# A change to a kernel

A Trainium2 kernel in raw Bass. Each change is traced through the code before it is run; then its result is given, and at the end why.

## The inputs

From the reference program:

~~~python
kernel_name = 'mk_macaron_d2_jaxref_r4_4a4f8f'
~~~

The reference program's inputs, by name, type and shape:

~~~text
L0_attn_x: float32 [8, 512, 256]
L0_attn_Wq: float32 [256, 256]
L0_attn_bq: float32 [256]
L0_attn_Wk: float32 [256, 256]
L0_attn_bk: float32 [256]
L0_attn_Wv: float32 [256, 256]
L0_attn_bv: float32 [256]
L0_attn_Wo: float32 [256, 256]
L0_attn_bo: float32 [256]
L0_attn_gamma: float32 [256]
L0_attn_beta: float32 [256]
L0_ffn_w_freq_real: float32 [256, 256]
L0_ffn_w_freq_imag: float32 [256, 256]
L0_ffn_bias: float32 [256]
L1_attn_w_in: float32 [256, 1024]
L1_attn_conv_w: float32 [512, 1, 4]
L1_attn_conv_b: float32 [512]
L1_attn_w_xproj: float32 [512, 32]
L1_attn_w_dt: float32 [512, 512]
L1_attn_b_dt: float32 [512]
L1_attn_A_log: float32 [512, 16]
L1_attn_D: float32 [512]
L1_attn_w_out: float32 [512, 256]
L1_attn_ln_g: float32 [256]
L1_attn_ln_b: float32 [256]
L1_ffn_gate_w: float32 [8, 256]
L1_ffn_gate_b: float32 [8]
L1_ffn_w0: float32 [8, 512, 256]
L1_ffn_b0: float32 [8, 512]
L1_ffn_w1: float32 [8, 512, 256]
L1_ffn_b1: float32 [8, 512]
L1_ffn_w2: float32 [8, 256, 512]
L1_ffn_b2: float32 [8, 256]
~~~

## The kernel

This version passes the check below. Parts that the changes do not touch are left out, as marked.

~~~python
from contextlib import ExitStack
import numpy as np
import concourse.bass as bass
# ... lines 4 to 9 stand in the diff
P = 128
NB, S, D = 8, 512, 256
TT = S // P
DC = D // P
H, DH = 16, 16
HG = 4
NG = H // HG
DI, NS, KC = 512, 16, 4
IC = DI // P
# ... lines 19 to 27 stand in the diff
    nc.all_engine_barrier(sems_to_clear=range(numbers[0], numbers[-1] + 1))
def linker(engine, sem):
    count = [0]
    def link(instruction):
        count[0] += 1
        instruction.then_inc(sem, 1)
        engine.wait_ge(sem, count[0])
# ... lines 35 to 60 stand in the diff
            last = nc.tensor.transpose(banks[c][:, q * P:(q + 1) * P], src[:, q, c * P:(c + 1) * P], ident[:, :])
        last.then_inc(done, 1)
def pe_project_tokens(nc, banks, lhs_t, weights, chunks, done):
    for q in range(TT):
# ... lines 65 to 67 left out
        if q % 2:
            last.then_inc(done, 1)
def mixer_matrix(nc, cos_d, sin_d, ncos_d, wr_d, wi_d, mix_d):
    with ExitStack() as ctx:
        sb = lambda n, s, t: ctx.enter_context(nc.sbuf_tensor(n, s, t))
        pb = lambda n: ctx.enter_context(nc.psum_tensor(n, [P, DC, D], F32))
# ... lines 74 to 77 left out
        with nc.Block() as block:
            @block.sync
            def _(sp):
                for dst, src in ((cos, cos_d), (sin, sin_d), (ncos, ncos_d), (wr, wr_d), (wi, wi_d)):
                    sp.dma_start(dst[:, :, :], src.rearrange("(c p) n -> p c n", p=P)).then_inc(t["mix_loaded"], 16)
                sp.wait_ge(t["mix_copied"], 1)
                sp.dma_start(mix_d.rearrange("(c p) n -> p c n", p=P), mix[:, :, :]).then_inc(t["mix_stored"], 16)
                sp.wait_ge(t["mix_stored"], 16)
            @block.tensor
            def _(pe):
# ... lines 88 to 103 left out
            def _(dve):
                for i, (dst, src) in enumerate(((pt, pt_ps), (nqt, nqt_ps))):
                    dve.wait_ge(t["parts_done"], i + 1)
                    nc.vector.tensor_copy(dst[:, :, :], src[:, :, :]).then_inc(t["parts_copied"], 1)
                dve.wait_ge(t["mix_done"], 1)
                nc.vector.tensor_scalar(mix[:, :, :], mix_ps[:, :, :], 0.5 / D, None, ALU.mult).then_inc(t["mix_copied"], 1)
        end_turn(nc, t)
def attention_stage(nc, x_d, x_out_d, w, tag="att"):
    with ExitStack() as ctx:
        sb = lambda n, s, t: ctx.enter_context(nc.sbuf_tensor(f"{tag}_{n}", s, t))
        pb = lambda n, s: ctx.enter_context(nc.psum_tensor(f"{tag}_{n}", s, F32))
        ident = sb("ident", [P, P], F32)
        pos = sb("pos", [P, TT, D], F32)
        mix, wq, wk, wv, wo = [sb(n, [P, DC, D], F32) for n in ("mix", "wq", "wk", "wv", "wo")]
        rows = {n: sb(n, [P, D], F32) for n in ("half_bias", "bv", "bo", "gamma", "beta")}
        bqc, bkc = sb("bqc", [P, DC], F32), sb("bkc", [P, DC], F32)
        ln = ln_buffers(sb)
        x0, xn, x0b, x1, h, hb, x1b, x2, x2b, o_tok = [
            sb(n, [P, TT, D], F32) for n in ("x0", "xn", "x0b", "x1", "h", "hb", "x1b", "x2", "x2b", "o_tok")]
        x_t = sb("x_t", [P, DC, S], F32)
# ... lines 124 to 139 left out
        setup = semaphores(nc, ctx, ["a_loaded", "pool_filled", "dve_filled"])
        loads = [(ident[:, :], w["ident"]), (pos[:, :, :], token_major(w["pos"]))]
# ... lines 142 to 146 left out
        with nc.Block() as block:
            @block.sync
            def _(sp):
                for dst, src in loads:
                    sp.dma_start(dst, src).then_inc(setup["a_loaded"], 16)
                sp.wait_ge(setup["a_loaded"], 16 * len(loads))
            @block.gpsimd
            def _(pool):
# ... lines 155 to 157 left out
                nc.gpsimd.memset(v_aug[:, :, :, 16:17], 1.0).then_inc(setup["pool_filled"], 1)
                pool.wait_ge(setup["pool_filled"], 3)
            @block.vector
            def _(dve):
                nc.vector.memset(k_st[96:98, :, :], 1.0).then_inc(setup["dve_filled"], 1)
                dve.wait_ge(setup["a_loaded"], 16 * len(loads))
                nc.vector.tensor_scalar(rows["half_bias"][:, :], rows["half_bias"][:, :], 0.5, None,
                                        ALU.mult).then_inc(setup["dve_filled"], 1)
        end_turn(nc, setup)
        t = semaphores(nc, ctx, ["x_loaded", "x_stored", "dve_step", "act_step", "pool_step", "var_ready", "rstd_ready",
# ... lines 168 to 174 stand in the diff
        q_piece, k_piece = (0, 0, 1, 1, 0, 2), (0, 1, 0, 1, 2, 0)
        with nc.Fori(0, NB) as b:
            with nc.Block() as block:
                @block.sync
                def _(sp):
                    sp.dma_start(x0[:, :, :], token_major(x_d[bass.ds(b * S, S), :])).then_inc(t["x_loaded"], 16)
                    ready = (t["hi_ready"], t["mid_ready"], t["lo_ready"])
                    for part in range(3):
                        sp.wait_ge(ready[part], 2)
# ... lines 184 to 196 left out
                def _(pool):
# ... lines 198 to 208 left out
                def _(act):
# ... lines 210 to 215 left out
                    for i in range(2 * DC):
                        act.wait_ge(t["qk_done"], i + 1)
                        bias = (bqc if i < DC else bkc)[:, i % DC:i % DC + 1]
# ... lines 219 to 252 left out
                    nc.vector.tensor_tensor(h[:, :, :], h[:, :, :], pos[:, :, :], ALU.add).then_inc(t["norm_ready"], 1)
# ... lines 254 to 404 left out
def mamba_stage(nc, x_d, x_out_d, w, tag="mamba"):
    with ExitStack() as ctx:
        sb = lambda n, s, t: ctx.enter_context(nc.sbuf_tensor(f"{tag}_{n}", s, t))
        pb = lambda n, s: ctx.enter_context(nc.psum_tensor(f"{tag}_{n}", s, F32))
        ident = sb("ident", [P, P], F32)
# ... lines 410 to 415 left out
        ln = ln_buffers(sb)
        x0, xm, xs, out = [sb(n, [P, TT, D], F32) for n in ("m_x0", "m_xm", "m_xs", "m_out")]
        x_t = sb("m_xt", [P, DC, S], F32)
# ... lines 419 to 426 left out
        setup = semaphores(nc, ctx, ["m_loaded", "pool_filled", "dve_filled", "act_filled"])
        loads = [(ident[:, :], w["ident"]), (pick[:, :, :], w["pick"]),
# ... lines 429 to 435 left out
        with nc.Block() as block:
            @block.sync
            def _(sp):
                for dst, src in loads:
                    sp.dma_start(dst, src).then_inc(setup["m_loaded"], 16)
                sp.wait_ge(setup["m_loaded"], 16 * len(loads))
            @block.gpsimd
            def _(pool):
                nc.gpsimd.memset(ln["neghalf"][:, :], -0.5).then_inc(setup["pool_filled"], 1)
                nc.gpsimd.memset(xpad[:, :, 0:KC - 1], 0.0).then_inc(setup["pool_filled"], 1)
                nc.gpsimd.memset(decay[:, :, :, 0:1], 0.0).then_inc(setup["pool_filled"], 1)
            @block.scalar
            def _(act):
                act.wait_ge(setup["m_loaded"], 16 * len(loads))
                nc.scalar.activation(a_neg[:, :, :], a_neg[:, :, :], ACT.Exp).then_inc(setup["act_filled"], 1)
            @block.vector
            def _(dve):
                dve.wait_ge(setup["act_filled"], 1)
                nc.vector.tensor_scalar(a_neg[:, :, :], a_neg[:, :, :], -1.0, None, ALU.mult).then_inc(setup["dve_filled"], 1)
        end_turn(nc, setup)
# ... lines 456 to 462 stand in the diff
            return one.rearrange("p (a s) -> p a s", a=1).broadcast_to([P, IC, S])
        def flat(x):
            return x.rearrange("p c s -> p (c s)")
        with nc.Fori(0, NB) as b:
            with nc.Block() as block:
                @block.sync
                def _(sp):
                    sp.dma_start(x0[:, :, :], token_major(x_d[bass.ds(b * S, S), :])).then_inc(t["x_loaded"], 16)
                    sp.wait_ge(t["out_ready"], 1)
                    sp.dma_start(token_major(x_out_d[bass.ds(b * S, S), :]), out[:, :, :]).then_inc(t["x_stored"], 16)
                    sp.wait_ge(t["x_stored"], 16)
                @block.gpsimd
                def _(pool):
# ... lines 476 to 487 left out
                def _(act):
# ... lines 489 to 528 left out
                    nc.vector.tensor_tensor(out[:, :, :], out[:, :, :], row(ln_b), ALU.add).then_inc(t["norm_ready"], 1)
# ... lines 530 to 571 left out
                    nc.vector.tensor_tensor(flat(yv[:, :, :]), flat(yv[:, :, :]), flat(zs[:, :, :]), ALU.mult).then_inc(t["y_ready"], 1)
# ... lines 573 to 579 left out
                def _(pe):
# ... lines 581 to 607 left out
                    for n in range(NS):
                        pe.wait_ge(t["read_ready"], n + 1)
                        if n + 2 < NS:
                            spread(n + 2)
                        for i in range(IC):
                            last = nc.tensor.matmul(banks["ya"][i], ident[:, :], read[:, n % 2, i, :], start=(n == 0), stop=(n == NS - 1))
                        last.then_inc(t["sum_done"], 1)
# ... lines 615 to 791 stand in the diff
    ang = 2 * np.pi * idx / D
    pos = np.arange(S, dtype=np.float32)[:, None]
    div = np.exp(np.arange(0, D, 2, dtype=np.float32) * np.float32(-np.log(10000.0) / D))
    pe = np.zeros((S, D), np.float32)
# ... lines 796 to 800 left out
    for part in range(3):
        pick[32 * part + np.arange(2 * NS), np.arange(2 * NS)] = 1.0
    pick = pick.astype(mybir.dt.np(BF16))
    out = {
# ... lines 805 to 812 left out
        "w_in": f("L1_attn_w_in"), "w_dt": f("L1_attn_w_dt"), "w_out": f("L1_attn_w_out"),
        "w_xproj3": np.concatenate([f("L1_attn_w_xproj")] * 3, axis=1),
        "ln_g": f("L1_attn_ln_g"), "ln_b": f("L1_attn_ln_b"),
        "conv_w": f("L1_attn_conv_w").reshape(IC, P, KC).transpose(1, 0, 2),
# ... lines 817 to 837 stand in the diff
    arrays = {"in_" + k: v for k, v in lay_out(**inputs).items()}
    arrays["in_x"] = np.ascontiguousarray(np.asarray(inputs["L0_attn_x"]).reshape(NB * S, D))
    nc = bacc.Bacc("TRN2", target_bir_lowering=False, num_devices=1)
    w = {k[3:]: nc.dram_tensor(k, a.shape, mybir.dt.from_np(a.dtype), kind="ExternalInput").ap() for k, a in arrays.items()}
    out_d = nc.dram_tensor("out_rows", (NB * S, D), F32, kind="ExternalOutput").ap()
# ... lines 843 to 845 left out
~~~

## The check

Each version is built for the chip and then run in the instruction-level simulator with its race detector on. The run must end, and the outputs must be finite and agree with the reference within bounds. A version can fail by a data race, a semaphore race, a deadlock, NaN or inf, wrong values, a read of memory that it has not written, or a refusal by the build. The simulator fills memory that was never written with NaN and refuses most reads of bytes that still belong to an earlier tile. The race detector takes semaphore waits and drains, with what follows from them, as order. Queue order serves between TensorE's matmuls and transposes, except in the row-tile case below; on another engine it does not order a compute instruction's write after an earlier compute instruction's read, whatever the distance. It also counts as data races, when nothing orders them, two engines on one PSUM bank and 32-partition quadrant, reads included; two matmuls from different row tiles of one tiling mode into one bank and quadrant; and two Pool instructions in which different Q7 cores both read or both write the same 16 partitions, the cores being counted from each operand's start partition. A wait on an engine's compute instruction covers its earlier compute instructions. Most reads of SBUF or PSUM bytes last written under another tensor's name are refused, padding included.

## Change 1, to the kernel above

~~~diff
--- before.py
+++ after.py
@@ -4,6 +4,7 @@
 from concourse import mybir
 F32 = mybir.dt.float32
 BF16 = mybir.dt.bfloat16
+I32 = mybir.dt.int32
 ALU = mybir.AluOpType
 ACT = mybir.ActivationFunctionType
 AX = mybir.AxisListType
@@ -19,9 +20,18 @@
 E, HID = 8, 512
 HC = HID // P
 EPS = 1e-5
+NT = NB * TT
+NTILE = 72
+TILES = 12
+FIRST_SEMAPHORE = 100
+SOFTWARE = 5
 NPIECE = 6
-def semaphores(nc, ctx, names):
-    return {n: ctx.enter_context(nc.semaphore(n)) for n in names}
+def semaphores(nc, ctx, names, after=None):
+    first = max(s.num for s in after.values()) + 1 if after else FIRST_SEMAPHORE + 2 * SOFTWARE
+    return {n: ctx.enter_context(nc.semaphore(n, num=first + i)) for i, n in enumerate(names)}
+def software_semaphores(nc, ctx, use):
+    names = ["sent", *(f"row_loaded{i}" for i in range(SOFTWARE - 1))]
+    return {n: ctx.enter_context(nc.semaphore(n, num=FIRST_SEMAPHORE + use * SOFTWARE + i)) for i, n in enumerate(names)}
 def end_turn(nc, sems):
     numbers = sorted(s.num for s in sems.values())
     assert numbers == list(range(numbers[0], numbers[-1] + 1))
@@ -35,26 +45,26 @@
     return link
 def token_major(dram_rows):
     return dram_rows.rearrange("(q p) d -> p q d", p=P)
-def dve_layernorm(nc, dve, link, src, dst, ln, var_ready, rstd_ready, turn):
-    for q in range(TT):
+def dve_layernorm(nc, dve, link, src, dst, ln, var_ready, rstd_ready, turn, tiles=TT):
+    for q in range(tiles):
         last = nc.vector.bn_stats(ln["stats"][:, q, :], src[:, q, :])
     link(last)
-    for q in range(TT):
+    for q in range(tiles):
         last = nc.vector.bn_aggr(ln["mv"][:, q, :], ln["stats"][:, q, :])
     link(last)
     nc.vector.tensor_scalar(ln["vareps"][:, :], ln["mv"][:, :, 1], EPS, None, ALU.add).then_inc(var_ready, 1)
     dve.wait_ge(rstd_ready, turn)
-    for q in range(TT):
+    for q in range(tiles):
         last = nc.vector.tensor_scalar(dst[:, q, :], src[:, q, :], ln["mv"][:, q, 0:1],
                                        ln["rstd"][:, q:q + 1], ALU.subtract, ALU.mult)
     return last
 def pool_rstd(nc, pool, ln, var_ready, rstd_ready, turn):
     pool.wait_ge(var_ready, turn)
     nc.gpsimd.tensor_tensor(ln["rstd"][:, :], ln["vareps"][:, :], ln["neghalf"][:, :], ALU.pow).then_inc(rstd_ready, 1)
-def ln_buffers(sb):
-    return {"stats": sb("ln_stats", [P, TT, 6], F32), "mv": sb("ln_mv", [P, TT, 2], F32),
-            "vareps": sb("ln_vareps", [P, TT], F32), "rstd": sb("ln_rstd", [P, TT], F32),
-            "neghalf": sb("ln_neghalf", [P, TT], F32)}
+def ln_buffers(sb, tiles=TT):
+    return {"stats": sb("ln_stats", [P, tiles, 6], F32), "mv": sb("ln_mv", [P, tiles, 2], F32),
+            "vareps": sb("ln_vareps", [P, tiles], F32), "rstd": sb("ln_rstd", [P, tiles], F32),
+            "neghalf": sb("ln_neghalf", [P, tiles], F32)}
 def pe_transpose_tokens(nc, banks, src, ident, done):
     for c in range(DC):
         for q in range(TT):
@@ -168,7 +178,7 @@
                            "biased", "norm_ready", "tr_done", "xt_ready", "tok_done", "tok_used",
                            "qk_done", "q_in", "k_in", "hi_ready", "mid_ready", "lo_ready", "stacked",
                            "v_done", "v_ready", "sc_done", "sc_used", "negmax_ready", "nmt_done", "nm_ready", *(f"nm_placed{g}" for g in range(NG)),
-                           "st_done", "probs_ready", "pv_done", "ot_ready", "otr_done", "o_ready"])
+                           "st_done", "probs_ready", "pv_done", "ot_ready", "otr_done", "o_ready"], after=setup)
         nm_placed = [t["nm_placed0"], t["nm_placed1"], t["nm_placed2"], t["nm_placed3"]]
         def bc(row):
             return row[:, :].rearrange("p (a d) -> p a d", a=1).broadcast_to([P, TT, D])
@@ -456,7 +466,7 @@
         t = semaphores(nc, ctx, ["x_loaded", "x_stored", "dve_step", "act_step", "var_ready", "rstd_ready", "norm_ready", "sum_ready",
                            "tr_done", "xt_ready", "in_done", "in_used", "conv_ready", "xb_ready", "xd_done", "bc_ready",
                            "dt_done", "u_ready", "abs_ready", "ln_ready", "dtx_ready", "b_done", "c_done", "b_ready",
-                           "decay_ready", "drive_ready", "scan_done", "read_ready", "sum_done", "y_ready", "tok_done", "out_ready"])
+                           "decay_ready", "drive_ready", "scan_done", "read_ready", "sum_done", "y_ready", "tok_done", "out_ready"], after=setup)
         def row(r):
             return r[:, :].rearrange("p (a d) -> p a d", a=1).broadcast_to([P, TT, D])
         def over_blocks(one):
@@ -615,177 +625,361 @@
                     pe.wait_ge(t["y_ready"], 1)
                     pe_project_tokens(nc, banks["b"], yv, w_out, IC, t["tok_done"])
             end_turn(nc, t)
-def dense_moe_stage(nc, x_d, x_out_d, w, tag="moe"):
+def moe_stage(nc, x_d, x_out_d, w, slots_d, expert_out_d, use=0, tag="moe"):
     with ExitStack() as ctx:
         sb = lambda n, s, t: ctx.enter_context(nc.sbuf_tensor(f"{tag}_{n}", s, t))
-        pb = lambda n, s: ctx.enter_context(nc.psum_tensor(f"{tag}_{n}", s, F32))
         ident = sb("ident", [P, P], F32)
-        w0, w1 = sb("w0", [P, DC, E, HID], F32), sb("w1", [P, DC, E, HID], F32)
-        w2 = sb("w2", [P, HC, E, D], F32)
-        b0, b1 = sb("b0", [P, E, HC], F32), sb("b1", [P, E, HC], F32)
-        b2 = sb("b2", [E, D], F32)
-        gate_w, gate_b = sb("gate_w", [P, DC, E], F32), sb("gate_b", [P, E], F32)
-        lower = sb("lower", [P, E, E], F32)
-        ln = ln_buffers(sb)
-        x0, xn, acc = [sb(n, [P, TT, D], F32) for n in ("d_x0", "d_xn", "d_acc")]
-        x_t = sb("d_xt", [P, DC, S], F32)
-        logit, expl, gates = [sb(n, [P, TT, E], F32) for n in ("logit", "expl", "gates")]
-        ahead, tie = sb("ahead", [P, TT, E, E], F32), sb("tie", [P, TT, E, E], F32)
-        rank, top, den = sb("rank", [P, TT, E], F32), sb("top", [P, TT], F32), sb("den", [P, TT], F32)
-        gates_t = sb("gates_t", [E, S], F32)
-        sil, hid = sb("sil", [P, 2, S], F32), sb("hid", [P, 2, HC, S], F32)
-        hp = pb("hp", [P, 4, S])
-        op = pb("op", [P, 2, S])
-        tp = pb("tp", [P, 2, S])
-        op_banks, tp_banks = [op[:, i, :] for i in range(2)], [tp[:, i, :] for i in range(2)]
-        setup = semaphores(nc, ctx, ["d_loaded", "pool_filled"])
-        loads = [(ident[:, :], w["ident"]), (w0[:, :, :, :], w["w0"]), (w1[:, :, :, :], w["w1"]), (w2[:, :, :, :], w["w2"]),
-                 (b0[:, :, :], w["b0"]), (b1[:, :, :], w["b1"]), (b2[:, :], w["b2"]), (gate_w[:, :, :], w["gate_w"]),
-                 (gate_b[:, :], w["gate_b"].partition_broadcast(P)), (lower[:, :, :], w["lower"].partition_broadcast(P))]
+        w0, w1, w2 = sb("w0", [P, DC, E * HID], F32), sb("w1", [P, DC, E * HID], F32), sb("w2", [P, HC, E * D], F32)
+        b0, b1, b2 = sb("b0", [P, E * HID], F32), sb("b1", [P, E * HID], F32), sb("b2", [P, E * D], F32)
+        slot = sb("slot", [P, 2, NT], I32)
+        weight = sb("weight", [P, 2, NT], F32)
+        expert_of = sb("expert_of", [P, NTILE], I32)
+        big = semaphores(nc, ctx, ["weights_loaded", "zeroed"])
+        soft = software_semaphores(nc, ctx, use)
+        with ExitStack() as part:
+            moe_route(nc, part, x_d, w, slots_d, tag, ident, (w0, w1, w2, b0, b1, b2), slot, weight, expert_of, big, soft)
+        with ExitStack() as part:
+            moe_experts(nc, part, slots_d, expert_out_d, tag, ident, (w0, w1, w2, b0, b1, b2), expert_of, big)
+        with ExitStack() as part:
+            moe_combine(nc, part, x_d, x_out_d, expert_out_d, tag, slot, weight, big, soft)
+        end_turn(nc, big)
+def moe_route(nc, ctx, x_d, w, slots_d, tag, ident, weights, slot, weight, expert_of, big, soft):
+    sb = lambda n, s, t: ctx.enter_context(nc.sbuf_tensor(f"{tag}_{n}", s, t))
+    pb = lambda n, s: ctx.enter_context(nc.psum_tensor(f"{tag}_{n}", s, F32))
+    HALF = NT // 2
+    gate_w, gate_b = sb("gate_w", [P, DC, E], F32), sb("gate_b", [P, E], F32)
+    lower = sb("lower", [P, E, E], F32)
+    before = sb("before", [P, P], F32)
+    ones = sb("ones", [P, P], F32)
+    keep = sb("keep", [P, E, NT], F32)
+    step = sb("step", [P, NT], F32)
+    number = sb("number", [P, NTILE], F32)
+    zeros = sb("zeros", [P, D], F32)
+    ln = ln_buffers(sb, HALF)
+    xn = sb("xn", [P, NT, D], F32)
+    x_t = sb("x_t", [P, 2, DC, S], F32)
+    logit, expl, gates, rank = [sb(n, [P, NT, E], F32) for n in ("logit", "expl", "gates", "rank")]
+    ahead, tie = sb("ahead", [P, NT, E, E], BF16), sb("tie", [P, NT, E, E], BF16)
+    is_first, is_second, chosen = [sb(n, [P, NT, E], F32) for n in ("is_first", "is_second", "chosen")]
+    top, den = sb("top", [P, NT], F32), sb("den", [P, NT], F32)
+    per_tile, running, base = [sb(n, [P, E, NT], F32) for n in ("per_tile", "running", "base")]
+    n_tiles, tiles_to, first_tile = [sb(n, [P, E], F32) for n in ("n_tiles", "tiles_to", "first_tile")]
+    place, picked = sb("place", [P, NT, E], F32), sb("picked", [P, NT, E], F32)
+    slot_f = sb("slot_f", [P, 2, NT], F32)
+    ended, expert_f = sb("ended", [P, NTILE, E], F32), sb("expert_f", [P, NTILE], F32)
+    tp, lp = pb("tp", [P, 4, S]), pb("lp", [P, 2, S])
+    cum, tot = pb("cum", [P, S]), pb("tot", [P, S])
+    t = semaphores(nc, ctx, ["x_loaded0", "x_loaded1", "r_loaded", "pool_filled", "dve_step", "var_ready", "rstd_ready", "norm_ready",
+                             "tr_done", "xt_ready", "logit_done", "logit_ready", "shift_ready", "exp_ready", "chosen_ready",
+                             "count_done", "slots_ready"], after=big)
+    x_loaded = [t["x_loaded0"], t["x_loaded1"]]
+    small = [(gate_w[:, :, :], w["gate_w"]), (gate_b[:, :], w["gate_b"].partition_broadcast(P)),
+             (lower[:, :, :], w["lower"].partition_broadcast(P)), (before[:, :], w["before"]), (ident[:, :], w["ident"]),
+             (keep[:, :, :], w["keep"].partition_broadcast(P)), (step[:, :], w["step"].partition_broadcast(P)),
+             (number[:, :], w["number"].partition_broadcast(P))]
+    w0, w1, w2, b0, b1, b2 = weights
+    large = [(w0[:, :, :], w["w0"]), (w1[:, :, :], w["w1"]), (w2[:, :, :], w["w2"]),
+             (b0[:, :], w["b0"].partition_broadcast(P)), (b1[:, :], w["b1"].partition_broadcast(P)),
+             (b2[:, :], w["b2"].partition_broadcast(P))]
+    def tiles_first(x):
+        return x.rearrange("p e q -> p q e")
+    def per_token(x):
+        return x.rearrange("p (q a) -> p q a", a=1).broadcast_to([P, NT, E])
+    with nc.Block() as block:
+        @block.sync
+        def _(sp):
+            for half in range(2):
+                rows = x_d[half * HALF * P:(half + 1) * HALF * P, :]
+                sp.dma_start(xn[:, half * HALF:(half + 1) * HALF, :], token_major(rows)).then_inc(x_loaded[half], 16)
+                if half == 0:
+                    for dst, src in small:
+                        sp.dma_start(dst, src).then_inc(t["r_loaded"], 16)
+            sp.wait_ge(t["pool_filled"], 3)
+            for j in range(NTILE):
+                sp.dma_start(slots_d[j * P:(j + 1) * P, :], zeros[:, :]).then_inc(big["zeroed"], 16)
+            for dst, src in large:
+                sp.dma_start(dst, src).then_inc(big["weights_loaded"], 16)
+            sp.wait_ge(big["weights_loaded"], 16 * len(large))
+        @block.gpsimd
+        def _(pool):
+            nc.gpsimd.memset(ln["neghalf"][:, :], -0.5).then_inc(t["pool_filled"], 1)
+            nc.gpsimd.memset(ones[:, :], 1.0).then_inc(t["pool_filled"], 1)
+            nc.gpsimd.memset(zeros[:, :], 0.0).then_inc(t["pool_filled"], 1)
+            pool.wait_ge(t["pool_filled"], 3)
+            for half in range(2):
+                pool_rstd(nc, pool, ln, t["var_ready"], t["rstd_ready"], half + 1)
+            pool.wait_ge(t["slots_ready"], 1)
+            pool.wait_ge(big["zeroed"], 16 * NTILE)
+            for q in range(NT):
+                for k in range(2):
+                    nc.gpsimd.indirect_dma_start(slots_d[:, :], bass.IndirectOffsetOnAxis(slot[:, k, q:q + 1], 0),
+                                                 xn[:, q, :], None, bounds_check=NTILE * P - 1, oob_is_err=True).then_inc(soft["sent"], 16)
+            pool.wait_ge(soft["sent"], 16 * 2 * NT)
+        @block.scalar
+        def _(act):
+            for g in range(NT // TT):
+                for c in range(DC):
+                    act.wait_ge(t["tr_done"], DC * g + c + 1)
+                    if g >= 2:
+                        act.wait_ge(t["logit_done"], g - 1)
+                    nc.scalar.copy(x_t[:, g % 2, c, :], tp[:, DC * (g % 2) + c, :]).then_inc(t["xt_ready"], 1)
+            act.wait_ge(t["shift_ready"], 1)
+            nc.scalar.activation(expl[:, :, :], logit[:, :, :], ACT.Exp).then_inc(t["exp_ready"], 1)
+        @block.vector
+        def _(dve):
+            link = linker(dve, t["dve_step"])
+            for half in range(2):
+                part = xn[:, half * HALF:(half + 1) * HALF, :]
+                dve.wait_ge(x_loaded[half], 16)
+                dve_layernorm(nc, dve, link, part, part, ln, t["var_ready"], t["rstd_ready"], half + 1, HALF).then_inc(t["norm_ready"], 1)
+                dve.wait_ge(t["norm_ready"], half + 1)
+            dve.wait_ge(t["r_loaded"], 16 * len(small))
+            for half in range(2):
+                dve.wait_ge(t["logit_done"], (half + 1) * NT // TT // 2)
+                last = nc.vector.tensor_tensor(logit[:, half * HALF:(half + 1) * HALF, :],
+                                               lp[:, half, 0:HALF * E].rearrange("p (q e) -> p q e", e=E),
+                                               gate_b[:, :].rearrange("p (a e) -> p a e", a=1).broadcast_to([P, HALF, E]), ALU.add)
+            link(last)
+            mine = logit[:, :, :].rearrange("p q (e a) -> p q e a", a=1).broadcast_to([P, NT, E, E])
+            others = logit[:, :, :].rearrange("p q (a e) -> p q a e", a=1).broadcast_to([P, NT, E, E])
+            lowers = lower[:, :, :].rearrange("p (a e) j -> p a e j", a=1).broadcast_to([P, NT, E, E])
+            nc.vector.tensor_tensor(ahead[:, :, :, :], others, mine, ALU.is_gt)
+            nc.vector.tensor_tensor(tie[:, :, :, :], others, mine, ALU.is_equal)
+            link(nc.vector.tensor_reduce(top[:, :], logit[:, :, :], axis=AX.X, op=ALU.max))
+            nc.vector.tensor_tensor(logit[:, :, :], logit[:, :, :], per_token(top[:, :]), ALU.subtract).then_inc(t["shift_ready"], 1)
+            link(nc.vector.tensor_tensor(tie[:, :, :, :], tie[:, :, :, :], lowers, ALU.mult))
+            link(nc.vector.tensor_tensor(ahead[:, :, :, :], ahead[:, :, :, :], tie[:, :, :, :], ALU.add))
+            link(nc.vector.tensor_reduce(rank[:, :, :], ahead[:, :, :, :], axis=AX.X, op=ALU.add))
+            nc.vector.tensor_scalar(is_first[:, :, :], rank[:, :, :], 0.0, None, ALU.is_equal)
+            nc.vector.tensor_scalar(is_second[:, :, :], rank[:, :, :], 1.0, None, ALU.is_equal)
+            nc.vector.tensor_scalar(chosen[:, :, :], rank[:, :, :], 2.0, None, ALU.is_lt).then_inc(t["chosen_ready"], 1)
+            dve.wait_ge(t["exp_ready"], 1)
+            dve.wait_ge(t["chosen_ready"], 1)
+            link(nc.vector.tensor_tensor(expl[:, :, :], expl[:, :, :], chosen[:, :, :], ALU.mult))
+            link(nc.vector.tensor_reduce(den[:, :], expl[:, :, :], axis=AX.X, op=ALU.add))
+            link(nc.vector.reciprocal(den[:, :], den[:, :]))
+            link(nc.vector.tensor_scalar(den[:, :], den[:, :], 0.5, None, ALU.mult))
+            link(nc.vector.tensor_tensor(gates[:, :, :], expl[:, :, :], per_token(den[:, :]), ALU.mult))
+            dve.wait_ge(t["count_done"], 2)
+            link(nc.vector.tensor_copy(per_tile[:, :, :], tot[:, 0:NT * E].rearrange("p (q e) -> p e q", e=E)))
+            link(nc.vector.tensor_tensor_scan(running[:, :, :].rearrange("p e q -> p (e q)"), keep[:, :, :].rearrange("p e q -> p (e q)"),
+                                              per_tile[:, :, :].rearrange("p e q -> p (e q)"), 0.0, ALU.mult, ALU.add))
+            count = running[:, :, NT - 1:NT].broadcast_to([P, E, NT])
+            steps = step[:, :].rearrange("p (a q) -> p a q", a=1).broadcast_to([P, E, NT])
+            link(nc.vector.tensor_tensor(base[:, :, :], count, steps, ALU.is_gt))
+            link(nc.vector.tensor_reduce(n_tiles[:, :], base[:, :, :], axis=AX.X, op=ALU.add))
+            link(nc.vector.tensor_tensor_scan(tiles_to[:, :], ones[:, 0:E], n_tiles[:, :], 0.0, ALU.mult, ALU.add))
+            link(nc.vector.tensor_tensor(first_tile[:, :], tiles_to[:, :], n_tiles[:, :], ALU.subtract))
+            link(nc.vector.tensor_tensor(per_tile[:, :, :], running[:, :, :], per_tile[:, :, :], ALU.subtract))
+            firsts = first_tile[:, :].rearrange("p (e a) -> p e a", a=1).broadcast_to([P, E, NT])
+            link(nc.vector.scalar_tensor_tensor(base[:, :, :], firsts, float(P), per_tile[:, :, :], ALU.mult, ALU.add))
+            link(nc.vector.tensor_tensor(place[:, :, :], cum[:, 0:NT * E].rearrange("p (q e) -> p q e", e=E), tiles_first(base[:, :, :]), ALU.add))
+            for k, mark in enumerate((is_first, is_second)):
+                link(nc.vector.tensor_tensor(picked[:, :, :], mark[:, :, :], place[:, :, :], ALU.mult))
+                link(nc.vector.tensor_reduce(slot_f[:, k, :], picked[:, :, :], axis=AX.X, op=ALU.add))
+                link(nc.vector.tensor_tensor(picked[:, :, :], mark[:, :, :], gates[:, :, :], ALU.mult))
+                link(nc.vector.tensor_reduce(weight[:, k, :], picked[:, :, :], axis=AX.X, op=ALU.add))
+            nc.vector.tensor_copy(slot[:, :, :], slot_f[:, :, :]).then_inc(t["slots_ready"], 1)
+            ends = tiles_to[:, :].rearrange("p (a e) -> p a e", a=1).broadcast_to([P, NTILE, E])
+            numbers = number[:, :].rearrange("p (j a) -> p j a", a=1).broadcast_to([P, NTILE, E])
+            link(nc.vector.tensor_tensor(ended[:, :, :], ends, numbers, ALU.is_le))
+            link(nc.vector.tensor_reduce(expert_f[:, :], ended[:, :, :], axis=AX.X, op=ALU.add))
+            link(nc.vector.tensor_scalar(expert_f[:, :], expert_f[:, :], float(E - 1), None, ALU.min))
+            link(nc.vector.tensor_copy(expert_of[:, :], expert_f[:, :]))
+        @block.tensor
+        def _(pe):
+            pe.wait_ge(t["r_loaded"], 16 * len(small))
+            pe.wait_ge(t["pool_filled"], 3)
+            def transpose_group(g):
+                pe.wait_ge(t["norm_ready"], g // (HALF // TT) + 1)
+                if g >= 2:
+                    pe.wait_ge(t["xt_ready"], DC * (g - 1))
+                pe_transpose_tokens(nc, [tp[:, DC * (g % 2) + c, :] for c in range(DC)], xn[:, g * TT:(g + 1) * TT, :], ident, t["tr_done"])
+            transpose_group(0)
+            for g in range(NT // TT):
+                if g + 1 < NT // TT:
+                    transpose_group(g + 1)
+                pe.wait_ge(t["xt_ready"], DC * (g + 1))
+                for q in range(TT):
+                    col = (g * TT + q) % HALF * E
+                    for c in range(DC):
+                        last = nc.tensor.matmul(lp[:, g * TT // HALF, col:col + E], x_t[:, g % 2, c, q * P:(q + 1) * P], gate_w[:, c, :],
+                                                start=(c == 0), stop=(c == DC - 1))
+                last.then_inc(t["logit_done"], 1)
+            pe.wait_ge(t["chosen_ready"], 1)
+            marks = chosen[:, :, :].rearrange("p q e -> p (q e)")
+            nc.tensor.matmul(cum[:, 0:NT * E], before[:, :], marks, start=True, stop=True).then_inc(t["count_done"], 1)
+            nc.tensor.matmul(tot[:, 0:NT * E], ones[:, :], marks, start=True, stop=True).then_inc(t["count_done"], 1)
+    end_turn(nc, t)
+def moe_experts(nc, ctx, slots_d, expert_out_d, tag, ident, weights, expert_of, big):
+    sb = lambda n, s, t: ctx.enter_context(nc.sbuf_tensor(f"{tag}_{n}", s, t))
+    pb = lambda n, s: ctx.enter_context(nc.psum_tensor(f"{tag}_{n}", s, F32))
+    w0, w1, w2, b0, b1, b2 = weights
+    NX = 4
+    xs, ys = sb("xs", [P, NX, D], F32), sb("ys", [P, 2, D], F32)
+    xs_t = sb("xs_t", [P, 2, DC, P], F32)
+    z, up, sil, hid = [sb(n, [P, 2, HID], F32) for n in ("z", "up", "sil", "hid")]
+    hid_t = sb("hid_t", [P, 2, HC, P], F32)
+    tp = pb("tpx", [P, S])
+    h0, h1 = pb("h0", [P, 2, S]), pb("h1", [P, 2, S])
+    hp = pb("hpx", [P, 2, S])
+    op = pb("opx", [P, S])
+    t = semaphores(nc, ctx, ["xs_loaded0", "xs_loaded1", "xs_loaded2", "xs_loaded3", "xs_tr_done", "xs_t_ready", "h1_done", "h0_done",
+                             "z_ready", "up_ready", "sil_ready", "hid_ready", "hid_tr_done", "hid_t_ready", "out_done", "ys_ready",
+                             "ys_stored0", "ys_stored1"], after=big)
+    xs_loaded = [t[f"xs_loaded{i}"] for i in range(NX)]
+    ys_stored = [t["ys_stored0"], t["ys_stored1"]]
+    with nc.Fori(0, NTILE // TILES) as r:
         with nc.Block() as block:
             @block.sync
             def _(sp):
-                for dst, src in loads:
-                    sp.dma_start(dst, src).then_inc(setup["d_loaded"], 16)
-                sp.wait_ge(setup["d_loaded"], 16 * len(loads))
+                def store(i):
+                    sp.wait_ge(t["ys_ready"], i + 1)
+                    sp.dma_start(expert_out_d[bass.ds((r * TILES + i) * P, P), :], ys[:, i % 2, :]).then_inc(ys_stored[i % 2], 16)
+                for i in range(TILES):
+                    if i >= NX:
+                        sp.wait_ge(t["xs_tr_done"], i - NX + 1)
+                    sp.dma_start(xs[:, i % NX, :], slots_d[bass.ds((r * TILES + i) * P, P), :]).then_inc(xs_loaded[i % NX], 16)
+                    if i >= NX:
+                        store(i - NX)
+                for i in range(TILES - NX, TILES):
+                    store(i)
+                for k in range(2):
+                    sp.wait_ge(ys_stored[k], 16 * (TILES // 2))
             @block.gpsimd
             def _(pool):
-                nc.gpsimd.memset(ln["neghalf"][:, :], -0.5).then_inc(setup["pool_filled"], 1)
-        end_turn(nc, setup)
-        t = semaphores(nc, ctx, ["x_loaded", "x_stored", "dve_step", "var_ready", "rstd_ready", "norm_ready", "tr_done", "xt_ready",
-                           "logit_done", "shift_ready", "exp_ready", "gate_ready", "gt_done", "gt_ready", "b2_done", "acc_ready",
-                           "h_done", "sil_ready", "hid_ready", "out_done", "comb_done", "out_ready"])
-        with nc.Fori(0, NB) as b:
-            with nc.Block() as block:
-                @block.sync
-                def _(sp):
-                    sp.dma_start(x0[:, :, :], token_major(x_d[bass.ds(b * S, S), :])).then_inc(t["x_loaded"], 16)
-                    sp.wait_ge(t["comb_done"], E)
-                    sp.dma_start(token_major(x_out_d[bass.ds(b * S, S), :]), acc[:, :, :]).then_inc(t["x_stored"], 16)
-                    sp.wait_ge(t["x_stored"], 16)
-                @block.gpsimd
-                def _(pool):
-                    pool_rstd(nc, pool, ln, t["var_ready"], t["rstd_ready"], 1)
-                @block.scalar
-                def _(act):
+                for i in range(TILES):
+                    pool.wait_ge(t["sil_ready"], i + 1)
+                    pool.wait_ge(t["up_ready"], i + 1)
+                    if i >= 2:
+                        pool.wait_ge(t["hid_tr_done"], i - 1)
+                    nc.gpsimd.tensor_tensor(hid[:, i % 2, :], up[:, i % 2, :], sil[:, i % 2, :], ALU.mult).then_inc(t["hid_ready"], 1)
+            @block.scalar
+            def _(act):
+                def copy_rows(i):
+                    act.wait_ge(t["xs_tr_done"], i + 1)
+                    if i >= 2:
+                        act.wait_ge(t["h0_done"], i - 1)
+                    nc.scalar.copy(xs_t[:, i % 2, :, :].rearrange("p c s -> p (c s)"), tp[:, 0:DC * P]).then_inc(t["xs_t_ready"], 1)
+                def copy_hidden(i):
+                    act.wait_ge(t["hid_tr_done"], i + 1)
+                    if i >= 2:
+                        act.wait_ge(t["out_done"], i - 1)
+                    nc.scalar.copy(hid_t[:, i % 2, :, :].rearrange("p c s -> p (c s)"), hp[:, i % 2, :]).then_inc(t["hid_t_ready"], 1)
+                copy_rows(0)
+                for i in range(TILES):
+                    if i + 1 < TILES:
+                        copy_rows(i + 1)
+                    act.wait_ge(t["z_ready"], i + 1)
+                    if i >= 2:
+                        act.wait_ge(t["hid_ready"], i - 1)
+                    nc.scalar.activation(sil[:, i % 2, :], z[:, i % 2, :], ACT.Silu).then_inc(t["sil_ready"], 1)
+                    if i:
+                        copy_hidden(i - 1)
+                copy_hidden(TILES - 1)
+            @block.vector
+            def _(dve):
+                def finish(i, e):
+                    dve.wait_ge(t["out_done"], i + 1)
+                    if i >= 2:
+                        dve.wait_ge(ys_stored[i % 2], 16 * (i // 2))
+                    nc.vector.tensor_tensor(ys[:, i % 2, :], op[:, 0:D], b2[:, bass.ds(e * D, D)], ALU.add).then_inc(t["ys_ready"], 1)
+                was = None
+                for i in range(TILES):
+                    e = dve.value_load(expert_of[0:1, bass.ds(r * TILES + i, 1)], min_val=0, max_val=E - 1)
+                    dve.wait_ge(t["h1_done"], i + 1)
+                    if i >= 2:
+                        dve.wait_ge(t["sil_ready"], i - 1)
+                    nc.vector.tensor_tensor(z[:, i % 2, :], h1[:, i % 2, :], b1[:, bass.ds(e * HID, HID)], ALU.add).then_inc(t["z_ready"], 1)
+                    dve.wait_ge(t["h0_done"], i + 1)
+                    if i >= 2:
+                        dve.wait_ge(t["hid_ready"], i - 1)
+                    nc.vector.tensor_tensor(up[:, i % 2, :], h0[:, i % 2, :], b0[:, bass.ds(e * HID, HID)], ALU.add).then_inc(t["up_ready"], 1)
+                    if i:
+                        finish(i - 1, was)
+                    was = e
+                finish(TILES - 1, was)
+            @block.tensor
+            def _(pe):
+                def transpose_rows(i):
+                    pe.wait_ge(xs_loaded[i % NX], 16 * (i // NX + 1))
+                    if i:
+                        pe.wait_ge(t["xs_t_ready"], i)
                     for c in range(DC):
-                        act.wait_ge(t["tr_done"], c + 1)
-                        nc.scalar.copy(x_t[:, c, :], tp_banks[c]).then_inc(t["xt_ready"], 1)
-                    act.wait_ge(t["shift_ready"], 1)
-                    nc.scalar.activation(expl[:, :, :], logit[:, :, :], ACT.Exp).then_inc(t["exp_ready"], 1)
-                    act.wait_ge(t["gt_done"], 1)
-                    nc.scalar.copy(gates_t[:, :], tp[0:E, 1, :]).then_inc(t["gt_ready"], 1)
-                    for n in range(E * HC):
-                        act.wait_ge(t["h_done"], n + 1)
-                        if n >= 2:
-                            act.wait_ge(t["hid_ready"], n - 1)
-                        nc.scalar.activation(sil[:, n % 2, :], hp[:, 2 * (n % 2) + 1, :], ACT.Silu,
-                                             bias=b1[:, n // HC, n % HC:n % HC + 1]).then_inc(t["sil_ready"], 1)
-                @block.vector
-                def _(dve):
-                    link = linker(dve, t["dve_step"])
-                    dve.wait_ge(t["x_loaded"], 16)
-                    dve_layernorm(nc, dve, link, x0, xn, ln, t["var_ready"], t["rstd_ready"], 1).then_inc(t["norm_ready"], 1)
-                    dve.wait_ge(t["logit_done"], 1)
-                    link(nc.vector.tensor_tensor(logit[:, :, :], tp[:, 0, 0:TT * E].rearrange("p (q e) -> p q e", q=TT),
-                                                 gate_b[:, :].rearrange("p (a e) -> p a e", a=1).broadcast_to([P, TT, E]), ALU.add))
-                    for q in range(TT):
-                        mine = logit[:, q, :].rearrange("p (e a) -> p e a", a=1).broadcast_to([P, E, E])
-                        others = logit[:, q, :].rearrange("p (a e) -> p a e", a=1).broadcast_to([P, E, E])
-                        nc.vector.tensor_tensor(ahead[:, q, :, :], others, mine, ALU.is_gt)
-                        last = nc.vector.tensor_tensor(tie[:, q, :, :], others, mine, ALU.is_equal)
-                    link(nc.vector.tensor_reduce(top[:, :], logit[:, :, :], axis=AX.X, op=ALU.max))
-                    for q in range(TT):
-                        last = nc.vector.tensor_tensor(tie[:, q, :, :], tie[:, q, :, :], lower[:, :, :], ALU.mult)
-                    link(last)
-                    nc.vector.tensor_tensor(logit[:, :, :], logit[:, :, :],
-                                            top[:, :].rearrange("p (q a) -> p q a", a=1).broadcast_to([P, TT, E]),
-                                            ALU.subtract).then_inc(t["shift_ready"], 1)
-                    for q in range(TT):
-                        last = nc.vector.tensor_tensor(ahead[:, q, :, :], ahead[:, q, :, :], tie[:, q, :, :], ALU.add)
-                    link(last)
-                    link(nc.vector.tensor_reduce(rank[:, :, :], ahead[:, :, :, :], axis=AX.X, op=ALU.add))
-                    link(nc.vector.tensor_scalar(rank[:, :, :], rank[:, :, :], 2.0, None, ALU.is_lt))
-                    dve.wait_ge(t["exp_ready"], 1)
-                    link(nc.vector.tensor_tensor(expl[:, :, :], expl[:, :, :], rank[:, :, :], ALU.mult))
-                    link(nc.vector.tensor_reduce(den[:, :], expl[:, :, :], axis=AX.X, op=ALU.add))
-                    link(nc.vector.reciprocal(den[:, :], den[:, :]))
-                    link(nc.vector.tensor_scalar(den[:, :], den[:, :], 0.5, None, ALU.mult))
-                    nc.vector.tensor_tensor(gates[:, :, :], expl[:, :, :],
-                                            den[:, :].rearrange("p (q a) -> p q a", a=1).broadcast_to([P, TT, E]),
-                                            ALU.mult).then_inc(t["gate_ready"], 1)
-                    for i in range(2):
-                        dve.wait_ge(t["b2_done"], i + 1)
-                        nc.vector.tensor_tensor(acc[:, 2 * i:2 * i + 2, :], op_banks[i].rearrange("p (a d) -> p a d", a=2),
-                                                x0[:, 2 * i:2 * i + 2, :], ALU.add).then_inc(t["acc_ready"], 1)
-                    def combine(e):
-                        for q in range(TT):
-                            dve.wait_ge(t["out_done"], 2 * e + q // 2 + 1)
-                            if q == 0:
-                                dve.wait_ge(t["acc_ready"], 2)
-                                if e:
-                                    dve.wait_ge(t["comb_done"], e)
-                            last = nc.vector.scalar_tensor_tensor(acc[:, q, :], op[:, q // 2, (q % 2) * D:(q % 2 + 1) * D],
-                                                                  gates[:, q, e:e + 1], acc[:, q, :], ALU.mult, ALU.add)
-                        last.then_inc(t["comb_done"], 1)
-                    for n in range(E * HC):
-                        e, hc = n // HC, n % HC
-                        if hc == 0 and e >= 2:
-                            dve.wait_ge(t["out_done"], 2 * (e - 1))
-                        dve.wait_ge(t["sil_ready"], n + 1)
-                        nc.vector.scalar_tensor_tensor(hid[:, e % 2, hc, :], hp[:, 2 * (n % 2), :], b0[:, e, hc:hc + 1], sil[:, n % 2, :],
-                                                       ALU.add, ALU.mult).then_inc(t["hid_ready"], 1)
-                        if hc == 2 and e:
-                            combine(e - 1)
-                    combine(E - 1)
-                @block.tensor
-                def _(pe):
-                    pe.wait_ge(t["norm_ready"], 1)
-                    pe_transpose_tokens(nc, tp_banks, xn, ident, t["tr_done"])
-                    pe.wait_ge(t["xt_ready"], DC)
-                    for q in range(TT):
+                        last = nc.tensor.transpose(tp[:, c * P:(c + 1) * P], xs[:, i % NX, c * P:(c + 1) * P], ident[:, :])
+                    last.then_inc(t["xs_tr_done"], 1)
+                def up_products(i, e):
+                    pe.wait_ge(t["xs_t_ready"], i + 1)
+                    if i >= 2:
+                        pe.wait_ge(t["up_ready"], i - 1)
+                    for out, wgt, done in ((h1, w1, t["h1_done"]), (h0, w0, t["h0_done"])):
                         for c in range(DC):
-                            last = nc.tensor.matmul(tp[:, 0, q * E:(q + 1) * E], x_t[:, c, q * P:(q + 1) * P], gate_w[:, c, :],
+                            last = nc.tensor.matmul(out[:, i % 2, :], xs_t[:, i % 2, c, :], wgt[:, c, bass.ds(e * HID, HID)],
                                                     start=(c == 0), stop=(c == DC - 1))
-                    last.then_inc(t["logit_done"], 1)
-                    def hidden(n):
-                        e, hc = n // HC, n % HC
-                        if n >= 2:
-                            pe.wait_ge(t["hid_ready"], n - 1)
-                        for j, wgt in enumerate((w0, w1)):
-                            for c in range(DC):
-                                last = nc.tensor.matmul(hp[:, 2 * (n % 2) + j, :], wgt[:, c, e, hc * P:(hc + 1) * P], x_t[:, c, :],
-                                                        start=(c == 0), stop=(c == DC - 1))
-                        last.then_inc(t["h_done"], 1)
-                    def down(e):
-                        pe.wait_ge(t["hid_ready"], HC * (e + 1))
-                        if e:
-                            pe.wait_ge(t["comb_done"], e)
-                        for q in range(TT):
-                            for hc in range(HC):
-                                last = nc.tensor.matmul(op[:, q // 2, (q % 2) * D:(q % 2 + 1) * D], hid[:, e % 2, hc, q * P:(q + 1) * P],
-                                                        w2[:, hc, e, :], start=(hc == 0), stop=(hc == HC - 1))
-                            if q % 2:
-                                last.then_inc(t["out_done"], 1)
-                    hidden(0)
-                    hidden(1)
-                    pe.wait_ge(t["gate_ready"], 1)
-                    for q in range(TT):
-                        last = nc.tensor.transpose(tp[0:E, 1, q * P:(q + 1) * P], gates[:, q, :], ident[:, :])
-                    last.then_inc(t["gt_done"], 1)
-                    pe.wait_ge(t["gt_ready"], 1)
-                    for q in range(TT):
-                        last = nc.tensor.matmul(op[:, q // 2, (q % 2) * D:(q % 2 + 1) * D], gates_t[:, q * P:(q + 1) * P], b2[:, :],
-                                                start=True, stop=True)
-                        if q % 2:
-                            last.then_inc(t["b2_done"], 1)
-                    pe.wait_ge(t["acc_ready"], 2)
-                    for n in range(2, E * HC):
-                        hidden(n)
-                        if n % HC == 0:
-                            down(n // HC - 1)
-                    down(E - 1)
-            end_turn(nc, t)
+                        last.then_inc(done, 1)
+                def transpose_hidden(i):
+                    pe.wait_ge(t["hid_ready"], i + 1)
+                    if i >= 2:
+                        pe.wait_ge(t["hid_t_ready"], i - 1)
+                    for c in range(HC):
+                        last = nc.tensor.transpose(hp[:, i % 2, c * P:(c + 1) * P], hid[:, i % 2, c * P:(c + 1) * P], ident[:, :])
+                    last.then_inc(t["hid_tr_done"], 1)
+                def down_products(i, e):
+                    pe.wait_ge(t["hid_t_ready"], i + 1)
+                    if i:
+                        pe.wait_ge(t["ys_ready"], i)
+                    for c in range(HC):
+                        last = nc.tensor.matmul(op[:, 0:D], hid_t[:, i % 2, c, :], w2[:, c, bass.ds(e * D, D)], start=(c == 0), stop=(c == HC - 1))
+                    last.then_inc(t["out_done"], 1)
+                transpose_rows(0)
+                was = None
+                for i in range(TILES):
+                    e = pe.value_load(expert_of[0:1, bass.ds(r * TILES + i, 1)], min_val=0, max_val=E - 1)
+                    if i + 1 < TILES:
+                        transpose_rows(i + 1)
+                    up_products(i, e)
+                    if i:
+                        transpose_hidden(i - 1)
+                        down_products(i - 1, was)
+                    was = e
+                transpose_hidden(TILES - 1)
+                down_products(TILES - 1, was)
+        end_turn(nc, t)
+def moe_combine(nc, ctx, x_d, x_out_d, expert_out_d, tag, slot, weight, big, soft):
+    sb = lambda n, s, t: ctx.enter_context(nc.sbuf_tensor(f"{tag}_{n}", s, t))
+    NR = SOFTWARE - 1
+    rows = sb("rows", [P, NR, 2, D], F32)
+    x = sb("xc", [P, NT, D], F32)
+    t = semaphores(nc, ctx, ["xc_loaded", "first_added", "added", "x_stored"], after=big)
+    row_loaded = [soft[f"row_loaded{i}"] for i in range(NR)]
+    with nc.Block() as block:
+        @block.sync
+        def _(sp):
+            sp.dma_start(x[:, :, :], token_major(x_d)).then_inc(t["xc_loaded"], 16)
+            for g in range(NT // TT):
+                sp.wait_ge(t["added"], TT * (g + 1))
+                sp.dma_start(token_major(x_out_d[g * S:(g + 1) * S, :]), x[:, g * TT:(g + 1) * TT, :]).then_inc(t["x_stored"], 16)
+            sp.wait_ge(t["x_stored"], 16 * (NT // TT))
+        @block.gpsimd
+        def _(pool):
+            for q in range(NT):
+                if q >= NR:
+                    pool.wait_ge(t["added"], q - NR + 1)
+                for k in range(2):
+                    nc.gpsimd.indirect_dma_start(rows[:, q % NR, k, :], None, expert_out_d[:, :],
+                                                 bass.IndirectOffsetOnAxis(slot[:, k, q:q + 1], 0),
+                                                 bounds_check=NTILE * P - 1, oob_is_err=True).then_inc(row_loaded[q % NR], 16)
+        @block.vector
+        def _(dve):
+            dve.wait_ge(t["xc_loaded"], 16)
+            for q in range(NT):
+                dve.wait_ge(row_loaded[q % NR], 32 * (q // NR + 1))
+                nc.vector.scalar_tensor_tensor(x[:, q, :], rows[:, q % NR, 0, :], weight[:, 0, q:q + 1], x[:, q, :],
+                                               ALU.mult, ALU.add).then_inc(t["first_added"], 1)
+                dve.wait_ge(t["first_added"], q + 1)
+                nc.vector.scalar_tensor_tensor(x[:, q, :], rows[:, q % NR, 1, :], weight[:, 1, q:q + 1], x[:, q, :],
+                                               ALU.mult, ALU.add).then_inc(t["added"], 1)
+    end_turn(nc, t)
 def lay_out(**a):
     f = lambda n: np.asarray(a[n])
     idx = np.outer(np.arange(D), np.arange(D)) % D
@@ -817,21 +1011,27 @@
         "A_log": f("L1_attn_A_log").reshape(IC, P, NS).transpose(1, 0, 2),
         "conv_b": f("L1_attn_conv_b").reshape(IC, P).T, "b_dt": f("L1_attn_b_dt").reshape(IC, P).T,
         "skip": f("L1_attn_D").reshape(IC, P).T,
-        "w0": f("L1_ffn_w0").reshape(E, HID, DC, P).transpose(3, 2, 0, 1), "w1": f("L1_ffn_w1").reshape(E, HID, DC, P).transpose(3, 2, 0, 1),
-        "w2": f("L1_ffn_w2").reshape(E, D, HC, P).transpose(3, 2, 0, 1),
-        "b0": f("L1_ffn_b0").reshape(E, HC, P).transpose(2, 0, 1), "b1": f("L1_ffn_b1").reshape(E, HC, P).transpose(2, 0, 1),
-        "b2": f("L1_ffn_b2"), "gate_w": f("L1_ffn_gate_w").reshape(E, DC, P).transpose(2, 1, 0), "gate_b": f("L1_ffn_gate_b"),
+        "w0": f("L1_ffn_w0").reshape(E, HID, DC, P).transpose(3, 2, 0, 1).reshape(P, DC, E * HID),
+        "w1": f("L1_ffn_w1").reshape(E, HID, DC, P).transpose(3, 2, 0, 1).reshape(P, DC, E * HID),
+        "w2": f("L1_ffn_w2").reshape(E, D, HC, P).transpose(3, 2, 0, 1).reshape(P, HC, E * D),
+        "b0": f("L1_ffn_b0").reshape(E * HID), "b1": f("L1_ffn_b1").reshape(E * HID), "b2": f("L1_ffn_b2").reshape(E * D),
+        "gate_w": f("L1_ffn_gate_w").reshape(E, DC, P).transpose(2, 1, 0), "gate_b": f("L1_ffn_gate_b"),
         "lower": np.tril(np.ones((E, E), np.float32), -1),
+        "before": np.triu(np.ones((P, P), np.float32), 1),
+        "keep": np.tile(np.arange(NT) > 0, (E, 1)).astype(np.float32),
+        "step": (P * np.arange(NT)).astype(np.float32), "number": np.arange(NTILE, dtype=np.float32),
     }
     return {k: np.ascontiguousarray(v) for k, v in out.items()}
 def build(nc, w, out_d):
     rows = lambda name: nc.dram_tensor(name, (NB * S, D), F32).ap()
     mix, x3, x4, x5 = nc.dram_tensor("mix_matrix", (D, D), F32).ap(), rows("x3_rows"), rows("x4_rows"), rows("x5_rows")
+    slots = nc.dram_tensor("slot_rows", (NTILE * P, D), F32).ap()
+    expert_out = nc.dram_tensor("expert_rows", (NTILE * P, D), F32).ap()
     mixer_matrix(nc, w["cos"], w["sin"], w["ncos"], w["w_real"], w["w_imag"], mix)
     attention_stage(nc, w["x"], x3, {**w, "mix": mix})
-    dense_moe_stage(nc, x3, x4, w, "moe1")
+    moe_stage(nc, x3, x4, w, slots, expert_out, 0, "moe1")
     mamba_stage(nc, x4, x5, w)
-    dense_moe_stage(nc, x5, out_d, w, "moe2")
+    moe_stage(nc, x5, out_d, w, slots, expert_out, 1, "moe2")
 def kernel(**inputs):
     import concourse.bacc as bacc
     from concourse.bass_utils import run_bass_kernel_spmd
~~~

### Trace

1. Hunks in order.
- `I32` and the constants NT=32, NTILE=72, TILES=12, FIRST_SEMAPHORE=100, SOFTWARE=5 are added.
- `semaphores` now fixes numbers, from 110 or from `after`+1. `software_semaphores` takes 100–104 (use 0) or 105–109 (use 1).
- `dve_layernorm` and `ln_buffers` gain `tiles`.
- Attention and mamba `t` sets get `after=setup`.
- `dense_moe_stage` is replaced by `moe_route`, `moe_experts` and `moe_combine`, with DRAM `slots_d` and `expert_out_d`, indirect DMAs and `value_load` offsets.
- `lay_out` flattens w0..b2 and adds `before`, `keep`, `step`, `number`.
- `build` allocates the two DRAM tensors and calls `moe_stage` with use 0 and 1.

2. Semaphores. `big` is 110–111. Route `t` is 112–128, experts 112–129, combine 112–115. Each range is contiguous and cleared by its `end_turn`. Attention is 110–112, then about 40 from 113, below 256. `soft` is never cleared, but each use has its own numbers and waits count from 0, assuming they start at 0. The mixer's call is in left-out lines.

3. SBUF per partition. Persistent: ident 512, w0/w1/w2 3×32768, b0/b1 2×16384, b2 8192, slot 256, weight 256, expert_of 288, giving 140576 B.
Route adds gate_w 64, gate_b 32, lower 256, before 512, ones 512, keep 1024, step 128, number 288, zeros 1024, ln 704, xn 32768, x_t 8192, four of 1024, ahead/tie 8192, three of 1024, top/den 256, three of 1024, 96, place/picked 2048, slot_f 256, ended 2304 and expert_f 288. That is 69184 B.
The total is 209760 B. The Trainium skill, "SBUF — State Buffer", gives about 208 KiB usable, so about 3,000 B are spare. About 45 tensors padded to 32 B still fit. Experts adds 28672 B and combine 40960 B.

4. PSUM. Route uses tp 4 + lp 2 + cum 1 + tot 1 = 8 banks. Experts uses 1+2+2+2+1 = 8. Both are exactly full.

5. Route pipeline. `tr_done` rises twice per group. Group g≥2 waits `xt_ready ≥ 2(g−1)`: for g=2 that is 2, the copies of group 0 out of banks 0–1. ACT at g=2 waits `logit_done ≥ 1` before overwriting `x_t[:,0]`, and at g=7 waits 6.
Does DVE's read of `lp[:,0]` meet PE? It waits `logit_done ≥ 4`, and groups 4–7 write `lp[:,1]`, another bank. Each q group completes before the next `start`, so clearing bits harms nothing.

6. In-place layernorm. `stats` and `mv` are rewritten in half 1 only after `dve.wait_ge(t["norm_ready"], half + 1)`. Pool's second `rstd` write follows `var_ready` 2, which is issued after that wait. `vareps` is rewritten after `rstd_ready` 1 was waited. All are ordered.

7. DVE neighbours in ranking. `ahead` and `tie` are written, then `link(tensor_reduce(top…))` covers both, so the in-place subtract on `logit` comes after those reads. `is_first`, `is_second` and `chosen` read `rank` after its link and are covered by `dve.wait_ge(t["chosen_ready"], 1)`. `expl` is read after `exp_ready`. `tot` and `cum` are read after `count_done ≥ 2`, each as the single PSUM input. Rewrites of `base`, `per_tile` and `picked` all follow links. Operands have at most four dims.
`tensor_reduce(rank, ahead)` adds bf16 inputs into an fp32 output. The values are at most 7 and exact, and the accumulating output is fp32. Whether the builder objects to bf16 inputs, the Trainium skill does not say.

8. Slot arithmetic. `before[k,m]=1` for k<m gives the exclusive count within a tile. `keep` is 0 at q=0, so the scan restarts per expert. `n_tiles` counts q with count > 128q, which is ceil(count/128); count ≤ 4096 gives at most 32. Over 8192 rows the sum is at most 64+7 = 71 < 72.
Slots are first_tile·128 + earlier tiles + within-tile count. They are unique, since ties are broken by `lower`. `expert_f` counts experts with `tiles_to ≤ j` and is capped at 7. For j=0 with expert 0 holding 8 tiles it gives 0, and for j=8 it gives 1.

9. Scatter. Are the zero fills ordered before it? `pool.wait_ge(big["zeroed"], 16 * NTILE)` waits the full 1152. `xn` and `slot` are covered by `slots_ready`. All 64 scatters name `slots_d[:, :]` with no waits between them, but their actual rows are disjoint by step 8, so no byte is written twice. A detector that tracked the whole pattern would flag them; that behaviour is not printed. Completion is `soft["sent"] ≥ 1024` before the barrier. SP waits the full `weights_loaded` 96.

10. Second use. The zero fill of `slots_d` follows moe1's loads, each waited by PE through `xs_loaded`. Stores to `expert_out_d` follow moe1's gathers, each waited by DVE. Barriers lie between them.

11. Experts loop, 6 trips of 12 tiles.
- `xs` slot i%4 is reloaded after `xs_tr_done ≥ i−3`, so one DMA is in flight per semaphore. For i=11 the wait on `xs_loaded3` is 48.
- `tp` for tile i waits `xs_t_ready ≥ i`, the previous copy.
- `h1`/`h0` slot reuse waits `up_ready ≥ i−1`, which also covers the earlier `z` read on DVE.
- `z` waits `sil_ready`; `up` and `sil` wait `hid_ready`; `hid` waits `hid_tr_done`; `hp` waits `hid_t_ready`; `hid_t` waits `out_done`; each at i−1.
- `op` waits `ys_ready ≥ i`.
- `ys` at i=2 waits `ys_stored0 ≥ 16`, and at i=11 `ys_stored1 ≥ 80`. The final waits are 96.

12. Deadlock? `finish(2)` needs `store(0)`, which SP issues after load 4, needing only `xs_tr_done ≥ 1` and `ys_ready ≥ 1`. In general `store(j)` follows load j+4, which needs transpose j. `finish(j+2)` gates `down_products(j+3)`, later on PE than transpose j. ACT's `copy_rows(i+1)` needs `h0_done ≥ i`, issued earlier by PE. PE's `down_products(i−1)` needs `copy_hidden(i−1)`, which follows `sil(i)`, `z(i)` and `up_products(i)`, all issued earlier. No cycle forms.

13. Dynamic operands. The register offsets sit on the moving operand and on DVE SBUF inputs, bounded 0–7, with N=512 and 256. `expert_of` was linked before the route barrier. PE holds 12 loaded values per body plus derived offsets; TILES=12 keeps this limited, but the register count is not printed. Empty tiles read zeros and stay finite.

14. Combine. Two gathers share `row_loaded[q%4]`, and DVE waits the full 32·(q//4+1). The next pair waits `added ≥ q−3`, so no early increment fills the count. For q=31 the wait is 256. `first_added` orders the two updates of `x`. Stores wait `added ≥ 4(g+1)`. The result is x + Σ gate·(expert + b2) with the 0.5 factor in `den`, matching the removed block.

15. Weighing. No printed line leaves a race, a cycle or an unwritten read. What remains is builder behaviour: the tight SBUF total, registers, the bf16 reduction and indirect DMA handling. The riskiest new access is the scatter into `slots_d`, closed by `pool.wait_ge(big["zeroed"], 16 * NTILE)` and unique slots. The version is forecast to pass.

Verdict before the run: it passes the check (chance of passing: 62 in 100).

### Result

The version passed the check.

## Why change 1 passed

A near version failed with a semaphore race:

~~~text
SemaphoreRace: Pool (I-5484) drains, which waits for semaphore $100 sent to reach 2048, the software DGE's count for the DMAs it queued on it, but the semaphore is at 1024 after being decremented or cleared without a dma_reset: on hardware Pool is still waiting (dma_reset the semaphore before clearing it).
~~~

From that version to this one (the hunks that bear on the fault; 2 others are left out):

~~~diff
--- before.py
+++ after.py
@@ -27,7 +27,10 @@
 SOFTWARE = 5
 NPIECE = 6
-def semaphores(nc, ctx, names, after=None, software=0):
-    first = max(s.num for s in after.values()) + 1 if after else FIRST_SEMAPHORE + SOFTWARE - software
+def semaphores(nc, ctx, names, after=None):
+    first = max(s.num for s in after.values()) + 1 if after else FIRST_SEMAPHORE + 2 * SOFTWARE
     return {n: ctx.enter_context(nc.semaphore(n, num=first + i)) for i, n in enumerate(names)}
+def software_semaphores(nc, ctx, use):
+    names = ["sent", *(f"row_loaded{i}" for i in range(SOFTWARE - 1))]
+    return {n: ctx.enter_context(nc.semaphore(n, num=FIRST_SEMAPHORE + use * SOFTWARE + i)) for i, n in enumerate(names)}
 def end_turn(nc, sems):
     numbers = sorted(s.num for s in sems.values())
@@ -632,14 +635,14 @@
         weight = sb("weight", [P, 2, NT], F32)
         expert_of = sb("expert_of", [P, NTILE], I32)
-        big = semaphores(nc, ctx, ["sent", *(f"row_loaded{i}" for i in range(SOFTWARE - 1)), "weights_loaded", "zeroed"],
-                         software=SOFTWARE)
+        big = semaphores(nc, ctx, ["weights_loaded", "zeroed"])
+        soft = software_semaphores(nc, ctx, use)
         with ExitStack() as part:
-            moe_route(nc, part, x_d, w, slots_d, tag, ident, (w0, w1, w2, b0, b1, b2), slot, weight, expert_of, big)
+            moe_route(nc, part, x_d, w, slots_d, tag, ident, (w0, w1, w2, b0, b1, b2), slot, weight, expert_of, big, soft)
         with ExitStack() as part:
             moe_experts(nc, part, slots_d, expert_out_d, tag, ident, (w0, w1, w2, b0, b1, b2), expert_of, big)
         with ExitStack() as part:
-            moe_combine(nc, part, x_d, x_out_d, expert_out_d, tag, slot, weight, big)
+            moe_combine(nc, part, x_d, x_out_d, expert_out_d, tag, slot, weight, big, soft)
         end_turn(nc, big)
-def moe_route(nc, ctx, x_d, w, slots_d, tag, ident, weights, slot, weight, expert_of, big):
+def moe_route(nc, ctx, x_d, w, slots_d, tag, ident, weights, slot, weight, expert_of, big, soft):
     sb = lambda n, s, t: ctx.enter_context(nc.sbuf_tensor(f"{tag}_{n}", s, t))
     pb = lambda n, s: ctx.enter_context(nc.psum_tensor(f"{tag}_{n}", s, F32))
@@ -711,6 +714,6 @@
                 for k in range(2):
                     nc.gpsimd.indirect_dma_start(slots_d[:, :], bass.IndirectOffsetOnAxis(slot[:, k, q:q + 1], 0),
-                                                 xn[:, q, :], None, bounds_check=NTILE * P - 1, oob_is_err=True).then_inc(big["sent"], 16)
-            pool.wait_ge(big["sent"], 16 * 2 * NT)
+                                                 xn[:, q, :], None, bounds_check=NTILE * P - 1, oob_is_err=True).then_inc(soft["sent"], 16)
+            pool.wait_ge(soft["sent"], 16 * 2 * NT)
         @block.scalar
         def _(act):
@@ -949,5 +952,5 @@
     x = sb("xc", [P, NT, D], F32)
     t = semaphores(nc, ctx, ["xc_loaded", "first_added", "added", "x_stored"], after=big)
-    row_loaded = [big[f"row_loaded{i}"] for i in range(NR)]
+    row_loaded = [soft[f"row_loaded{i}"] for i in range(NR)]
     with nc.Block() as block:
         @block.sync
@@ -1027,7 +1030,7 @@
     mixer_matrix(nc, w["cos"], w["sin"], w["ncos"], w["w_real"], w["w_imag"], mix)
     attention_stage(nc, w["x"], x3, {**w, "mix": mix})
-    moe_stage(nc, x3, x4, w, slots, expert_out, "moe1")
+    moe_stage(nc, x3, x4, w, slots, expert_out, 0, "moe1")
     mamba_stage(nc, x4, x5, w)
-    moe_stage(nc, x5, out_d, w, slots, expert_out, "moe2")
+    moe_stage(nc, x5, out_d, w, slots, expert_out, 1, "moe2")
 def kernel(**inputs):
     import concourse.bacc as bacc
~~~

The weak place is the semaphores that GpSimd's indirect DMAs increment. In the near version `sent` and `row_loaded0..3` sat inside `big`, from number 100, and `end_turn(nc, big)` cleared them after `moe1`. `moe2` then queued another 64 scatters on the same `$100 sent`. Each stage adds `16 * 2 * NT` = 1024. The software DGE's count therefore stood at 2 × 1024 = 2048, while the cleared semaphore reached only 1024. These are the message's two numbers. The drain I-5484 is likely in the barrier after `moe2`'s routing.

The rule comes from the message: a Pool drain waits for the software DGE's running count for the DMAs queued on a semaphore, so a semaphore that is cleared and then takes more of GpSimd's DMAs is to get a `dma_reset` before the clear. The Trainium skill, "DMA: Bandwidth & Descriptors", says that a DMA semaphore is dedicated and is 0 at first use.

This version keeps it right with `software_semaphores`: `num=FIRST_SEMAPHORE + use * SOFTWARE + i` gives 100–104 to `moe1` and 105–109 to `moe2`. In the printed code `soft` never reaches `end_turn`, and other sets start at `FIRST_SEMAPHORE + 2 * SOFTWARE` = 110 or above, so no cleared range covers them. The `row_loaded` semaphores likely had the same fault; the message does not name them. Behaviour on the chip is not run.

The trace in hindsight. Step 2 held the deciding fact, "`soft` is never cleared, but each use has its own numbers", yet treated it only as wait arithmetic and missed the drain rule. Step 15 therefore named the scatter ordering as the riskiest access instead. Step 2 rested on left-out lines for the mixer, while its "about 40" for attention could be counted from printed lines as 37, 113–149; steps 3 (padding), 7, 9 and 13 rested on unprinted builder or detector behaviour. The pass settles, for the build and simulator only, the 209760 B total, the bf16 reduction, the register use and the 64 unordered scatters.

To carry over. When a change adds GpSimd indirect DMAs to a stage that is called more than once, check whether a barrier clears their semaphores between calls. If one does, giving each call its own uncleared numbers outside every cleared range, or a `dma_reset` before the clear, avoids this fault.
